# A change to a kernel

A Trainium2 kernel in raw Bass. Each change is traced through the code before it is run; then its result is given, and at the end why.

## The inputs

From the reference program:

~~~python
kernel_name = 'mk_macaron_d1_jaxref_r8_0dd04a'
~~~

The reference program's inputs, by name, type and shape:

~~~text
L0_attn_x: float32 [1, 2048, 128]
L0_attn_in_w: float32 [128, 512]
L0_attn_conv_w: float32 [256, 1, 4]
L0_attn_conv_b: float32 [256]
L0_attn_x_proj_w: float32 [256, 96]
L0_attn_dt_w: float32 [64, 256]
L0_attn_dt_b: float32 [256]
L0_attn_A_log: float32 [256, 16]
L0_attn_D: float32 [256]
L0_attn_out_w: float32 [256, 128]
L0_attn_norm_w: float32 [128]
L0_ffn_Wqkv: float32 [6, 128, 3072]
L0_ffn_q_scale: float32 [6, 64]
L0_ffn_k_scale: float32 [6, 64]
L0_ffn_Wo: float32 [6, 1024, 128]
L0_ffn_ln_g: float32 [6, 128]
L0_ffn_ln_b: float32 [6, 128]
L0_ffn_W1: float32 [6, 128, 682]
L0_ffn_b1: float32 [6, 682]
L0_ffn_W2: float32 [6, 341, 128]
L0_ffn_b2: float32 [6, 128]
~~~

## The kernel

This version passes the check below. Parts that the changes do not touch are left out, as marked.

~~~python
import numpy as np
import concourse.bass as bass
from concourse import mybir
from contextlib import ExitStack
F32 = mybir.dt.float32
F32R = mybir.dt.float32r
BF16 = mybir.dt.bfloat16
ALU = mybir.AluOpType
ACT = mybir.ActivationFunctionType
AX = mybir.AxisListType
L = 2048
D = 128
NT = 16
NL = 6
N = NT * NL
RAMP = 28
H = 16
UNITS = N // 4 + 1
CH = [(0, 128), (128, 128), (256, 85)]
EXP_LN = 6
TG = 8
P_G, P_B, P_B2, P_BA, P_BG = 0, 1, 2, 3, 6
NP = 9
M_NW, M_CB, M_D, M_CW, M_AL = 0, 1, 3, 5, 13
NM = 45
def build(nc, xT, consts, wqk, wvo, w1, w2, lpar, qks, mpar, in_w, xp_w, dt_w, out_w, out):
    ctx = ExitStack()
    with ctx:
        def sb(name, shape, dt=F32):
            return ctx.enter_context(nc.sbuf_tensor(name, shape, dt))
        def sem(name):
            return ctx.enter_context(nc.semaphore("s_" + name))
# ... lines 33 to 39 stand in the diff
        MP = sb("MP", [128, NM])
        TAB = sb("TAB", [128, TG, 4, 64])
        SS = sb("SS", [128, 2, 32])
        SL = sb("SL", [128, 2, 32])
        RN = sb("RN", [128, 2, 32])
        MX = sb("MX", [128, 2, 16])
        SM = sb("SM", [128, 2, 16])
        RI = sb("RI", [128, 2, 16])
        WH, WL = sb("WH", [128, 4096], F32R), sb("WL", [128, 4096], F32R)
        XH, XL = sb("XH", [128, 1536], F32R), sb("XL", [128, 1536], F32R)
        W1H, W1L = sb("W1H", [128, 682], F32R), sb("W1L", [128, 682], F32R)
        XNH, XNL = sb("XNH", [128, 512], F32R), sb("XNL", [128, 512], F32R)
        ARENA = sb("ARENA", [128, 33762])
        VT1 = sb("VT1", [128, 2048])
        MD = nc.dram_tensor("MD", (NL, 128, 2048), F32, kind="Internal").ap()
        EB = sb("EB", [128, 3])
        eps, lnb, eps2 = EB[:, 0:1], EB[:, 1:2], EB[:, 2:3]
        PS = ctx.enter_context(nc.psum_tensor("PS", [128, 4, 1024], F32))
        PSB = PS[:, :, :].rearrange("p s (h n) -> p (s h) n", h=2)
        top = [0]
        def take(n):
            top[0] += n
            assert top[0] <= 33762, top[0]
            return ARENA[:, top[0] - n:top[0]]
        def heads(ap, n=H):
            return ap.rearrange("p (h d) -> p h d", h=n)
        def bc(ap, n):
            return ap.unsqueeze(2).broadcast_to([128, ap.shape[1], n])
        def by_pairs(ap):
            return ap.rearrange("p (h t) -> p h t", h=8)
        def by_halves(ap):
            return ap.rearrange("p (s j k) -> p s j k", s=2, j=H)
        def tables(act):
            return act.add_instruction(mybir.InstLoadActFuncSet(
                name=nc.get_next_instruction_name(), act_func_set_id=EXP_LN, ins=[], outs=[]))
        A, B = take(L + 1), take(L + 1)
        WS, MS = take(2048), take(2048)
        W1 = take(682)
        W2 = [take(384) for _ in range(2)]
        pad = take(790)
        SQ = take(1024)
        QN, KN, QT = ([take(1024) for _ in range(2)] for _ in range(3))
        VT = (take(2048), VT1)
        T2 = take(1024)
        KT = [take(1280) for _ in range(2)]
        SB, P = (take(1024) for _ in range(2))
        OT4 = take(512)
        PTS = take(1024)
        HG = take(1536)
        V4 = [take(1536) for _ in range(2)]
        V3 = [take(512), take(512), pad[:, 0:512]]
        QKR = take(1280)
        VO0 = ARENA[:, 28354:30402]
        SX, RS, XC = HG[:, 0:512], HG[:, 512:1024], HG[:, 1024:1536]
        SXI, RSI = (SQ[:, 0:512], SQ[:, 512:1024], SQ[:, 0:512], SX), (T2[:, 0:512], T2[:, 512:1024], T2[:, 0:512], RS)
        top[0] = 0
        DB = [take(1024).rearrange("p (b t) -> p b t", b=2) for _ in range(2)]
        PR = [take(1024).rearrange("p (b t) -> p b t", b=2) for _ in range(2)]
        top[0] = 0
        hb = take(L)
        top[0] = 2 * (L + 1)
        MRS, MRH, HB = (take(L) for _ in range(3))
        XPW = take(192)
        assert top[0] <= 2 * (L + 1) + 6336
        top[0] = 2 * (L + 1) + 6336
        UC, RES, DL, DU = (take(2 * L).rearrange("p (c b t) -> p c b t", c=4, b=2) for _ in range(4))
        Y = DU
        ST = [take(1024).rearrange("p (b t) -> p b t", b=2) for _ in range(3)]
        BC = [take(1024) for _ in range(3)]
        CS = take(32)
        MW = take(256 + 256 + 256)
        DTW, OTW, DG = MW[0:65, 0:256], MW[:, 256:512], MW[:, 512:768]
        top[0] = 28354
        INW, SQX = take(512), take(1536)
        top[0] = 15554
        XCM = take(L)
        HR, SEL = WH[:, 0:L], WL[:, 0:32]
        NA = MP[:, M_AL:M_AL + 32]
        PSF = PS[:, :, :].rearrange("p s n -> p (s n)")
        SXT, RST, XCT = SQ[:, 0:512], SQ[:, 512:1024], T2[:, 0:512]
        def unit_tiles(u):
            return range(4 * u, 4 * u + 4) if u < UNITS - 2 else range(2 * u + N - 2 * UNITS, 2 * u + N - 2 * UNITS + 2)
        def unit(u):
            if u < UNITS - 2:
                return 512 * (u % 4), 512, slice(0, 512)
            o = 256 * (u - UNITS + 2)
            return 1536 + o, 256, slice(o, o + 256)
        const0_in, tab_in, const_in, out_put = (sem(n) for n in ("const0_in", "tab_in", "const_in", "out_put"))
        x_in = [sem(f"x_in{c}") for c in range(4)]
        ws_in = [sem(f"ws_in{g}") for g in range(2)]
        vo_in, mv_done, mv_ev, mv_put, mv_in, qk_in = (sem(n) for n in (
            "vo_in", "mv_done", "mv_ev", "mv_put", "mv_in", "qk_in"))
# ... lines 132 to 139 stand in the diff
        w_hi, w_lo = ([sem(f"{n}{g}") for g in ("q", "k", "va", "vb")] for n in ("w_hi", "w_lo"))
        q_done, k_done, va_done, vb_done = sem("q_done"), sem("k_done"), sem("va_done"), sem("vb_done")
        q_sq, k_sq, q_rot, k_rot, q_add, k_add, q_ss, k_ss = (sem(a + b) for b in (
            "_sq", "_rot", "_add", "_ss") for a in "qk")
        ss_max, ss_ln, rn_done, q_nrm, k_nrm, va_ev, vb_ev = (sem(n) for n in (
            "ss_max", "ss_ln", "rn_done", "q_nrm", "k_nrm", "va_ev", "vb_ev"))
        qT_done, kT_done, PT_done = (sem(n + "_done") for n in ("qT", "kT", "PT"))
        qT_ev, kT_ev, PT_ev, o_ev = (sem(n + "_ev") for n in ("qT", "kT", "PT", "o"))
        car_done, car_ev = sem("car_done"), sem("car_ev")
        S_done, mx_done, sub_done, exp_done, sm_done, ri_done = (sem(n + "_done") for n in (
            "S", "mx", "sub", "exp", "sm", "ri"))
        p_nrm, pv_done, oT_done, res_done = (sem(n) for n in ("p_nrm", "pv_done", "oT_done", "res_done"))
        f_mu, f_sq, f_var, f_ln, f_rs, f_xm, f_hi, f_lo, f_y, f_done = (
            sem("f_" + n) for n in ("mu", "sq", "var", "ln", "rs", "xm", "hi", "lo", "y", "done"))
        b_mul, b_add = sem("b_mul"), sem("b_add")
        f_hg, f_gelu, f_h = ([sem(f"f_{n}{j}") for j in range(3)] for n in ("hg", "gelu", "h"))
        w2_half, b2_half, x_half = sem("w2_half"), sem("b2_half"), sem("x_half")
        m_sel, m_na, m_neg, m_one = (sem("m_" + n) for n in ("sel", "na", "neg", "one"))
        m_mu, m_xc, m_sq, m_var, m_lnh, m_lnr, m_rh, m_rs, m_hb, m_xn, m_xs = (sem("m_" + n) for n in (
            "mu", "xc", "sq", "var", "lnh", "lnr", "rh", "rs", "hb", "xn", "xs"))
        m_u, m_g, m_c0, m_cv, m_uc, m_re, m_xp, m_xd, m_xh, m_xl = (sem("m_" + n) for n in (
            "u", "g", "c0", "cv", "uc", "re", "xp", "xd", "xh", "xl"))
        m_dt, m_min, m_ex, m_sp, m_dl, m_du, m_dw = (sem("m_" + n) for n in (
            "dt", "min", "ex", "sp", "dl", "du", "dw"))
        m_bc, m_bev, m_cs, m_pr, m_dg, m_y, m_yd, m_out, m_done = (sem("m_" + n) for n in (
            "bc", "bev", "cs", "pr", "dg", "y", "yd", "out", "done"))
        m_da, m_db, m_sc = ([sem(f"m_{n}{b}") for b in range(2)] for n in ("da", "db", "sc"))
        def mean_in(pe, r, c):
            if r == 0:
                pe.wait_ge(x_in[c], 16)
            else:
                pe.wait_ge(m_done, c + 1)
                if c < 2:
                    pe.wait_ge(m_bev, 63 + c)
                elif c == 2:
                    pe.wait_ge(m_sc[0], 64)
                    pe.wait_ge(m_sc[1], 64)
            nc.tensor.matmul(PS[:, c, 0:512], centre, X[:, 512 * c:512 * c + 512], start=True, stop=True).then_inc(i_mu, 1)
        def var_in(pe, r, c):
            pe.wait_ge(i_sq, 4 * r + c + 1)
            nc.tensor.matmul(PS[:, c, 512:1024], onesd, SXI[c], start=True, stop=True).then_inc(i_var, 1)
        def tensor_stack(pe, r):
            n0, c0, l0 = N * r, UNITS * r, NL * r
            def after_tile(eng, sem, n):
                if n >= 0:
                    eng.wait_ge(sem, n0 + min(n, N - 1) + 1)
            def after_chunk(eng, sem, c):
                if c >= 0:
                    eng.wait_ge(sem, c0 + min(c, N // 4 - 1) + 1)
            def project(n, g, slot, done):
                x = slice(128 * (n % 12), 128 * (n % 12) + 128)
# ... lines 191 to 311 left out
            def carry(n):
                if not 0 <= n < N or n % TG:
                    return
                prev = by_pairs(KT[(n - 1) % 2])
                if n == 0:
                    pe.wait_ge(pad_set, r + 1)
# ... lines 318 to 333 left out
            def score_masks(n, slot=3):
                for win in range(4):
                    pick = 32 * (n % NT == 0 and win == 0)
                    for par in range(2):
                        a, b = 64 * par, 64 * par + 64
                        nc.tensor.matmul(
                            PS[32 * win:32 * win + 32, slot, 512 * par:512 * par + 512], MK[a:b, pick:pick + 32],
                            MK[a:b, 64:128].unsqueeze(1).broadcast_to([64, 8, 64]), start=True, stop=False,
                            skip_group_check=True)
            def scores(n):
# ... lines 344 to 348 left out
                if n == 0:
                    pe.wait_ge(i_done, 4 * r + 4)
                    if r == 0:
                        pe.wait_ge(masks_set, 1)
# ... lines 353 to 399 left out
            def centre_product(u, bank):
                q0, w, o = unit(u)
                nc.tensor.matmul(PSB[:, bank, 0:w], centre, B[:, q0:q0 + w], start=True, stop=True).then_inc(f_mu, 1)
# ... lines 403 to 490 left out
            def finish_tiles():
                def tile(sem, n):
                    pe.wait_ge(sem, n0 + n + 1)
                def units(sem, u):
                    pe.wait_ge(sem, c0 + u + 1)
# ... lines 496 to 747 left out
        def scalar_stack(act, r):
# ... lines 749 to 839 left out
                if n == 1:
                    act.wait_ge(k_ss, n0 + 1)
                elif n:
                    act.wait_ge(q_ss, n0 + n + 1)
                act.activation(SQ if n > 1 else SB, PS[:, 0 if n > 1 else 1, :], ACT.Square).then_inc(k_sq, 1)
            def inverse_norms(n):
                if not 0 <= n < N:
                    return
                act.wait_ge(ss_max, n0 + n + 1)
                act.activation(SL[:, n % 2, :], SS[:, n % 2, :], ACT.Ln, scale=65536.0).then_inc(ss_ln, 1)
                if n >= 2:
                    act.wait_ge(q_nrm, n0 + n - 1)
                    act.wait_ge(k_nrm, n0 + n - 1)
                act.wait_ge(ss_ln, n0 + n + 1)
                act.activation(RN[:, n % 2, :], SL[:, n % 2, :], ACT.Exp, scale=-0.5, bias=lnb).then_inc(rn_done, 1)
            def v_evacuate_low(n, slot=2):
                if not 0 <= n < N:
                    return
                act.wait_ge(va_done, n0 + n + 1)
                if n >= 2:
                    act.wait_ge(v_in[n % 2], 256 * ((n0 + n) // 2))
                act.activation(VT[n % 2][:, 0:1024], PS[:, slot, :], ACT.Copy).then_inc(va_ev, 1)
                if n == 0:
                    v_evacuate_high(0, 1)
            def v_evacuate_high(n, slot=3):
                if not 0 <= n < N or n == 0 and slot == 3:
                    return
                act.wait_ge(vb_done, n0 + n + 1)
                if n >= 2:
                    act.wait_ge(v_in[n % 2], 256 * ((n0 + n) // 2))
                act.activation(VT[n % 2][:, 1024:2048], PS[:, slot, :], ACT.Copy).then_inc(vb_ev, 1)
            def q_evacuate(n, slot=2):
                if not 0 <= n < N:
                    return
                act.wait_ge(qT_done, n0 + n + 1)
                if n >= 2:
                    act.wait_ge(S_done, n0 + n - 1)
                act.activation(QT[n % 2], PS[:, slot, :], ACT.Copy).then_inc(qT_ev, 1)
            def k_evacuate(n, slot=1):
                if not 0 <= n < N:
                    return
                act.wait_ge(kT_done, n0 + n + 1)
                if n >= 2:
                    act.wait_ge(S_done, n0 + n - 1)
                if n >= 1:
                    act.wait_ge(car_ev, n0 + n)
                act.activation(by_pairs(KT[n % 2])[:, :, 32:160], by_pairs(PS[:, slot, :]), ACT.Copy).then_inc(kT_ev, 1)
            def carry_evacuate(n):
                if not 0 <= n < N:
                    return
                dst, prev = by_pairs(KT[n % 2])[:, :, 0:32], by_pairs(KT[(n - 1) % 2])[:, :, 128:160]
                if n >= 2:
                    act.wait_ge(S_done, n0 + n - 1)
                if n % TG == 0:
                    act.wait_ge(car_done, (n0 + n) // TG + 1)
                    act.activation(dst, by_pairs(PSB[:, 2 if n else 5, 0:256]), ACT.Copy, scale=fall).then_inc(car_ev, 1)
                else:
                    act.wait_ge(kT_ev, n0 + n)
                    act.activation(dst, prev, ACT.Copy).then_inc(car_ev, 1)
            def exponentials(n):
                if not 0 <= n < N:
                    return
                act.wait_ge(sub_done, n0 + n + 1)
                if n >= 1:
                    act.wait_ge(PT_done, n0 + n)
                else:
                    act.wait_ge(q_add, n0 + 2)
                act.activation(by_halves(P), SB.rearrange("p (j s k) -> p s j k", j=H, s=2), ACT.Exp,
                               scale=8.0).then_inc(exp_done, 1)
            def p_evacuate(n, slot=2):
                if not 0 <= n < N:
                    return
                act.wait_ge(PT_done, n0 + n + 1)
                if n >= 1:
                    act.wait_ge(pv_done, n0 + n)
                act.activation(PTS, PS[:, slot, :], ACT.Copy).then_inc(PT_ev, 1)
            def o_evacuate(n, bank=2):
                if not 0 <= n < N:
                    return
                act.wait_ge(pv_done, n0 + n + 1)
                if n >= 4:
                    act.wait_ge(oT_done, c0 + n // 4)
                act.activation(OT4[:, 128 * (n % 4):128 * (n % 4) + 128], PSB[:, bank, 0:128], ACT.Copy).then_inc(o_ev, 1)
            def square(u, bank):
                q0, w, x = unit(u)
                act.wait_ge(f_mu, c0 + u + 1)
                if u >= UNITS - 2:
                    act.wait_ge(k_ss, n0 + N)
                elif u:
                    act.wait_ge(f_y, c0 + u)
                sq = SX if u < UNITS - 2 else SXT[:, x]
                act.activation(sq, PSB[:, bank, 0:w], ACT.Square).then_inc(f_sq, 1)
            def ffn_square(x):
                if 0 <= x < N and x % 4 == 3:
                    square(x // 4, 3)
            def inverse_root(u, bank):
                q0, w, x = unit(u)
                rs = RS if u < UNITS - 2 else RST[:, x]
                act.wait_ge(f_var, c0 + u + 1)
                act.activation(rs, PSB[:, bank, 0:w], ACT.Ln, bias=eps).then_inc(f_ln, 1)
                act.wait_ge(f_ln, c0 + u + 1)
                act.activation(rs, rs, ACT.Exp, scale=-0.5).then_inc(f_rs, 1)
            def ffn_rsqrt(x):
                if 0 <= x < N and x % 4 == 3:
                    inverse_root(x // 4, 2)
            def high_part(u):
                q0, w, x = unit(u)
                xc = XC if u < UNITS - 2 else XCT[:, x]
# ... lines 948 to 983 left out
            if r == 0:
                act.wait_ge(eps_set, 1)
# ... lines 986 to 1155 left out
        def layer_tables(l, g):
            scale = QKR[:, (l - 1) * 256:l * 256] if l else QKS[:, :]
            nc.vector.tensor_tensor(
                TAB[:, g, :, :], tab0[:, 256 * g:256 * g + 256].rearrange("p (a b) -> p a b", a=4),
                scale.rearrange("p (a b) -> p a b", a=4), ALU.mult).then_inc(tab_set, 1)
        def vector_stack(dve, r):
# ... lines 1162 to 1183 left out
            def table(n, j):
                return TAB[:, n % TG, j, :].rearrange("p (s d) -> p s d", s=2).unsqueeze(1).broadcast_to([128, H, 2, 32])
            def q_rotate1(n):
# ... lines 1187 to 1189 left out
                dve.wait_ge(tab_set, TG * (l0 + n // NT) + n % TG + 1)
# ... lines 1191 to 1209 left out
            def k_rotate2(n):
# ... lines 1211 to 1218 left out
                if n % NT >= NT - TG and n // NT + 1 < NL:
                    dve.wait_ge(k_rot, n0 + n + 1)
                    dve.wait_ge(qk_in, 16 * (r + 1))
                    layer_tables(n // NT + 1, n % TG)
# ... lines 1223 to 1263 left out
            def unit_residual(u, bank):
                q0, w, x = unit(u)
                dve.wait_ge(oT_done, c0 + u + 1)
                nc.vector.tensor_tensor(B[0:64, q0:q0 + w], PSB[0:64, bank, 0:w], A[0:64, q0:q0 + w], ALU.add)
                nc.vector.tensor_tensor(B[64:128, q0 + 1:q0 + w + 1], PSB[64:128, bank, 0:w], A[64:128, q0 + 1:q0 + w + 1],
# ... lines 1269 to 1281 left out
            def half_input(u):
# ... lines 1283 to 1285 left out
                nc.vector.scalar_tensor_tensor(X[0:64, q0:q0 + w], B[0:64, q0:q0 + w], 0.5, X[0:64, q0:q0 + w],
                                               ALU.mult, ALU.add)
                nc.vector.scalar_tensor_tensor(X[64:128, q0:q0 + w], B[64:128, q0 + 1:q0 + w + 1], 0.5,
# ... lines 1289 to 1297 left out
                par, h = LP[:, l * NP:(l + 1) * NP], HG[0:fn, 512 * j + x.start:512 * j + x.stop]
                dve.wait_ge(f_gelu[j], c0 + u + 1)
                nc.vector.scalar_tensor_tensor(h, PSF[0:fn, 512 * bank:512 * bank + w], par[0:fn, P_BA + j:P_BA + j + 1], h,
                                               ALU.add, ALU.mult).then_inc(f_h[j], 1)
            def gate0(x):
                if 0 <= x < N and x % 4 == 3:
                    gate(x // 4, 0, 2 * 2)
            def gate1(x):
                if 0 <= x < N and x % 4 == 3:
                    gate(x // 4, 1, 2 * 3)
            def gate2(x):
                if 0 <= x < N and x % 4 == 3:
                    gate(x // 4, 2, 2 * 1)
            def low_part(u):
                q0, w, x = unit(u)
                dve.wait_ge(f_hi, c0 + u + 1)
                nc.vector.tensor_tensor(XNL[:, x], XCT[:, x], XNH[:, x].bitcast(F32), ALU.subtract).then_inc(f_lo, 1)
            def half_output(u, bank):
                q0, w, x = unit(u)
                b2 = LP[:, (NL - 1) * NP + P_B2:(NL - 1) * NP + P_B2 + 1]
                dve.wait_ge(f_y, c0 + u + 1)
                dve.wait_ge(b2_half, 1)
                dve.wait_ge(x_half, 5 * r + u - 4 * (NL - 1) + 1)
                if u >= UNITS - 2:
                    nc.vector.tensor_scalar(X[:, q0:q0 + w], PSB[:, bank, 0:w], b2, None, ALU.add, ALU.bypass).then_inc(f_done, 1)
                    return
                nc.vector.scalar_tensor_tensor(X[0:64, q0:q0 + w], PSB[0:64, bank, 0:w], b2[0:64, :],
                                               X[0:64, q0:q0 + w], ALU.add, ALU.add)
                nc.vector.scalar_tensor_tensor(X[64:128, q0:q0 + w], PSB[64:128, bank, 0:w], b2[64:128, :],
                                               X[64:128, q0:q0 + w], ALU.add, ALU.add).then_inc(f_done, 1)
            def ffn_residual(x):
                if not 0 <= x < N or x % 4 != 3:
                    return
                c = x // 4
                l, q0 = c // 4, 512 * (c % 4)
                if l == NL - 1:
                    half_output(c, 3)
                    return
                par = LP[:, l * NP:(l + 1) * NP]
                dve.wait_ge(f_y, c0 + c + 1)
                nc.vector.scalar_tensor_tensor(A[0:64, q0:q0 + 512], PSB[0:64, 3, :], par[0:64, P_B2:P_B2 + 1],
                                               B[0:64, q0:q0 + 512], ALU.add, ALU.add)
                nc.vector.scalar_tensor_tensor(A[64:128, q0 + 1:q0 + 513], PSB[64:128, 3, :],
                                               par[64:128, P_B2:P_B2 + 1], B[64:128, q0 + 1:q0 + 513],
                                               ALU.add, ALU.add).then_inc(f_done, 1)
                if c % 4 == 3:
                    w1_low(l + 1)
                    if l + 1 == NL - 1:
                        dve.wait_ge(w2_in[1], 16 * (3 * r + 3))
                        nc.vector.tensor_scalar(W2[1], W2[1], 0.5, None, ALU.mult, ALU.bypass).then_inc(w2_half, 1)
            nc.vector.memset(A[64:128, 0:1], 0.0)
# ... lines 1349 to 1362 stand in the diff
                    dve.wait_ge(mv_done, t + 1)
                    nc.vector.tensor_copy(MS[:, 1024 * t:1024 * t + 1024], PS[:, 3, :]).then_inc(mv_ev, 1)
            for s in range(114):
                if s == 18 + 2:
                    scale_in(3)
                    if r == 0:
# ... lines 1369 to 1374 stand in the diff
                k_rotate2(s - 19)
                k_sums(s - 19)
                row_sums(s - 21)
                floor_sums(s - 19)
                gate0(s - 24)
                gate1(s - 24)
                gate2(s - 24)
                q_rotate1(s - 18)
                q_rotate2(s - 18)
                q_sums(s - 18)
                fold_bias(s - 20)
                ffn_residual(s - 24)
                row_max(s - 20)
                ffn_normalise(s - 23)
                subtract_max(s - 20)
                k_rotate1(s - 18)
            u = UNITS - 3
            k_rotate2(95)
            k_sums(95)
            floor_sums(95)
            residual(91)
            row_sums(93)
            row_max(94)
            subtract_max(94)
            normalise(u, 3)
            half_input(u)
            row_sums(94)
            row_max(95, 0)
            subtract_max(95, 0)
            row_sums(95)
            gate(u, 1, 0)
            gate(u, 2, 2)
            gate(u, 0, 4)
            unit_residual(u + 1, 7)
            half_input(u + 1)
            half_output(u, 3)
            normalise(u + 1, 4)
            low_part(u + 1)
            if r == 0:
                keep_centred(dve, 0, 1)
                keep_centred(dve, 1, 3)
            unit_residual(u + 2, 7)
            half_input(u + 2)
            normalise(u + 2, 4)
            low_part(u + 2)
            if r == 0:
                keep_centred(dve, 2, 5)
            gate(u + 1, 0, 0)
            gate(u + 1, 1, 1)
            gate(u + 1, 2, 3)
            gate(u + 2, 0, 6)
            gate(u + 2, 1, 7)
            gate(u + 2, 2, 2)
            half_output(u + 1, 5)
            half_output(u + 2, 4)
        def keep_centred(dve, c, bank):
            dve.wait_ge(m_mu, c + 1)
            if c == 3:
                dve.wait_ge(m_sq, 4)
            nc.vector.tensor_copy(XCM[:, 512 * c:512 * c + 512], PSB[:, bank, :]).then_inc(m_xc, 1)
        def vector_mamba(dve):
            chunks = [slice(512 * c, 512 * c + 512) for c in range(4)]
            def scaled(c):
                dve.wait_ge(m_rh, 1 + (c == 3))
                dve.wait_ge(m_xc, c + 1)
                nc.vector.scalar_tensor_tensor(hb[:, chunks[c]], XCM[:, chunks[c]], MP[:, M_NW:M_NW + 1], MRH[:, chunks[c]],
                                               ALU.mult, ALU.mult).then_inc(m_hb, 1)
            def taps(c):
                for k in range(3):
                    for b in (1, 0):
                        i = 6 * c + 2 * k + 1 - b
                        if k:
                            dve.wait_ge(m_cv, i - 1)
                        else:
                            dve.wait_ge(m_c0, 2 * c + 2 - b)
                        e = 3 - k if c == 0 else 0
                        t0 = 2048 * b + 512 * c + k - 3
                        nc.vector.scalar_tensor_tensor(
                            UC[:, c, b, e:512], PSF[:, t0 + e:t0 + 512], MP[:, M_CW + 4 * b + k:M_CW + 4 * b + k + 1],
                            UC[:, c, b, e:512], ALU.mult, ALU.add).then_inc(m_cv, 1)
            for c in range(3):
                scaled(c)
            keep_centred(dve, 3, 3)
            taps(0)
            scaled(3)
            for c in range(1, 4):
                taps(c)
            def keep_ranks(c):
                dve.wait_ge(m_xp, c + 1)
                nc.vector.tensor_copy(HB[0:64, chunks[c]], PSB[0:64, 4 + c, :]).then_inc(m_xd, 1)
            def low_ranks(c):
                dve.wait_ge(m_xh, c + 1)
                nc.vector.tensor_tensor(HR[96:128, chunks[c]], PSB[64:96, 4 + c, :], HR[64:96, chunks[c]].bitcast(F32),
                                        ALU.subtract).then_inc(m_xl, 1)
            def bounded(c):
                dve.wait_ge(m_dt, c + 1)
                nc.vector.tensor_scalar(DL[:, c, :, :], PSB[:, 2 * c:2 * c + 2, :], 20.0, None,
                                        ALU.min, ALU.bypass).then_inc(m_min, 1)
            def step(c):
                dve.wait_ge(m_sp, c + 1)
                nc.vector.tensor_tensor(DL[:, c, :, :], PSB[:, 2 * c:2 * c + 2, :], DL[:, c, :, :], ALU.max).then_inc(m_dl, 1)
            def input_step(c):
# ... lines 1477 to 1483 stand in the diff
            for b in range(2):
                last = nc.vector.tensor_scalar(DG[:, 128 * b:128 * b + 128], ident, MP[:, M_D + b:M_D + b + 1], None,
                                               ALU.mult, ALU.bypass)
            last.then_inc(m_dg, 1)
            low_ranks(0)
            keep_ranks(1)
            low_ranks(1)
            keep_ranks(2)
            bounded(0)
            low_ranks(2)
            keep_ranks(3)
            bounded(1)
            low_ranks(3)
            bounded(2)
            step(0)
            bounded(3)
            for c in range(1, 4):
                step(c)
            input_step(2)
            input_step(3)
            def drive(k):
                if k:
                    dve.wait_ge(m_bc, k + 1)
                else:
                    dve.wait_ge(m_bev, 1)
                if k in (0, 16):
                    dve.wait_ge(m_du, k // 16 + 1)
                elif k in (32, 48):
                    dve.wait_ge(m_dw, k // 16 - 1)
                if k >= 2:
                    dve.wait_ge(m_sc[0], k - 1)
                if k % 4 == 3:
                    dve.wait_ge(m_sc[1], k - 1)
                    nc.vector.tensor_tensor(DB[k % 2], DU[:, k // 16, :, :],
                                            PSB[:, 2 * (k % 2):2 * (k % 2) + 1, :].broadcast_to([128, 2, 512]),
                                            ALU.mult).then_inc(m_db[0], 1)
                else:
                    nc.vector.tensor_tensor(DB[k % 2][:, 0, :], DU[:, k // 16, 0, :], PSB[:, 2 * (k % 2), :],
                                            ALU.mult).then_inc(m_db[0], 1)
            def scan(k, b):
                h, n = k // 16, k % 16
                dve.wait_ge(m_da[b], k + 1)
                if b == 0 or k % 4 == 3:
                    dve.wait_ge(m_db[0], k + 1)
                else:
                    dve.wait_ge(m_db[1], k + 1 - (k + 1) // 4)
                if b == 0 and k >= 3:
                    dve.wait_ge(m_pr, k - 2)
                    if k < 51:
                        dve.wait_ge(m_cs, k - 2)
# ... lines 1534 to 1561 left out
        def pool_stack(pool, r):
# ... lines 1563 to 1625 left out
            if r == 0:
                nc.gpsimd.memset(V3[2], 0.0)
                nc.gpsimd.memset(KT[1], 0.0).then_inc(pad_set, 1)
# ... lines 1629 to 1631 left out
            if r == 1:
# ... lines 1633 to 1635 left out
                nc.gpsimd.memset(KT[1], 0.0).then_inc(pad_set, 1)
# ... lines 1637 to 1693 left out
                    pool.wait_ge(m_dw, k // 16 - 1)
                if k >= 2:
                    pool.wait_ge(m_sc[1], k - 1)
                nc.gpsimd.tensor_tensor(DB[k % 2][:, 1, :], DU[:, k // 16, 1, :], BC[k % 3][:, 0:512], ALU.mult).then_inc(m_db[1], 1)
            def read_out(k):
                pool.wait_ge(m_sc[0], k + 1)
                pool.wait_ge(m_sc[1], k + 1)
                if k >= 2:
                    pool.wait_ge(m_y, k - 1)
                c = BC[k % 3][:, 512:1024].unsqueeze(1).broadcast_to([128, 2, 512])
                nc.gpsimd.tensor_tensor(PR[k % 2], ST[k % 3], c, ALU.mult).then_inc(m_pr, 1)
            drive(0)
            for k in range(64):
                if k < 63:
                    drive(k + 1)
                read_out(k)
        def sync_stack(sp, r):
            n0, c0, l0 = N * r, UNITS * r, NL * r
            def load_projection(l):
                for g in range(2):
                    s = slice(1024 * g, 1024 * g + 1024)
                    sp.dma_start(WS[:, s], wqk[l, :, s]).then_inc(ws_in[g], 16)
            def load_down(l):
                sp.dma_start(W2[l % 2], w2[l]).then_inc(w2_in[l % 2], 16)
            def load_up(l):
                sp.dma_start(W1, w1[l]).then_inc(w1_in, 16)
            def put_merged(l):
                sp.wait_ge(mv_ev, 2 * l + 2)
                sp.dma_start(MD[l], MS).then_inc(mv_put, 16)
            def load_merged(l):
                sp.dma_start(MS, MD[l]).then_inc(mv_in, 16)
            def spread(n, a):
                p, c = slice(32 * a, 32 * a + 32), slice(512 * a, 512 * a + 512)
                for j in range(4):
                    dst = V4[n % 2][p, 512 * j:512 * j + 512] if j < 3 else V3[n % 3][p, :]
                    sp.dma_start(dst, VT[n % 2][32 * j:32 * j + 32, c]).then_inc(v_in[n % 2], 16)
            def spread_values(n):
                if n == 0 and r == 0:
                    sp.wait_ge(mv_done, 2)
                if n >= 2:
                    sp.wait_ge(pv_done, n0 + n - 1)
                sp.wait_ge(vb_ev, n0 + n + 1)
                for a in (2, 3):
                    spread(n, a)
                sp.wait_ge(va_ev, n0 + n + 1)
                for a in (0, 1):
                    spread(n, a)
            if r == 1:
                load_projection(0)
                sp.wait_ge(mv_put, 16 * NL)
# ... lines 1744 to 1753 stand in the diff
            for l in range(2):
                load_down(l)
            if r == 1:
                sp.wait_ge(m_out, 4)
            sp.dma_start(QKR, qks[:, 256:NL * 256]).then_inc(qk_in, 16)
            for n in range(N):
                spread_values(n)
                l, T = divmod(n, NT)
                if r == 0 and n == 0:
                    put_merged(0)
                if l + 1 < NL and T == 2:
                    for g in range(2):
                        sp.wait_ge(w_lo[g], l0 + l + 1)
                    if r == 0:
                        sp.dma_start(WS, wvo[l + 1]).then_inc(vo_in, 16)
                    else:
                        load_projection(l + 1)
                        for g in range(2, 4):
                            sp.wait_ge(w_lo[g], l0 + l + 1)
                        load_merged(l + 1)
                if l + 1 < NL and T == 10 and r == 0:
                    sp.wait_ge(mv_done, 2 * l + 4)
                    load_projection(l + 1)
                    put_merged(l + 1)
                if l + 1 < NL and T == 12:
                    sp.wait_ge(w1_lo, l0 + l + 1)
                    if r == 0:
                        sp.wait_ge(b_add, l + 1)
                    load_up(l + 1)
                if 1 <= l < NL - 1 and T == 13:
                    sp.wait_ge(f_y, c0 + 4 * l)
                    load_down(l + 1)
        block = ctx.enter_context(nc.Block())
        @block.sync
        def _(sp):
            sp.dma_start(C[:, 0:512], consts[:, 0:512]).then_inc(const0_in, 16)
            for c in range(4):
                sp.dma_start(X[:, 512 * c:512 * c + 512], xT[:, 512 * c:512 * c + 512]).then_inc(x_in[c], 16)
            sync_stack(sp, 0)
            sp.wait_ge(pv_done, N - 1)
            sp.dma_start(INW, in_w).then_inc(inw_in, 16)
            sp.wait_ge(f_done, UNITS)
            for a, b in ((XPW, xp_w), (DTW, dt_w), (OTW, out_w)):
                sp.dma_start(a, b).then_inc(mw_in, 16)
            sp.wait_ge(m_g, 8)
            sp.wait_ge(m_xs, 4)
            sp.wait_ge(m_hb, 4)
            sp.wait_ge(m_dt, 4)
            sync_stack(sp, 1)
            for u, a, b in ((UNITS - 3, 0, 1536), (UNITS - 2, 1536, 1792), (UNITS - 1, 1792, 2048)):
# ... lines 1804 to 1806 left out
        @block.scalar
        def _(act):
            scalar_stack(act, 0)
            act.wait_ge(f_done, UNITS)
            scalar_mamba(act)
            scalar_stack(act, 1)
        @block.tensor
        def _(pe):
            tensor_stack(pe, 0)
            pe.wait_ge(f_done, UNITS)
            tensor_mamba(pe)
            tensor_stack(pe, 1)
        @block.vector
        def _(dve):
            vector_stack(dve, 0)
            dve.wait_ge(f_done, UNITS)
            vector_mamba(dve)
            vector_stack(dve, 1)
        @block.gpsimd
        def _(pool):
            nc.gpsimd.memset(eps, 1e-5)
            nc.gpsimd.memset(eps2, 1e-10)
            nc.gpsimd.memset(lnb, float(8 * np.log(2.0))).then_inc(eps_set, 1)
            pool_stack(pool, 0)
            pool.wait_ge(f_done, UNITS)
            pool_mamba(pool)
            pool_stack(pool, 1)
def shape_constants():
    half = np.arange(0, 64, 2, dtype=np.float32)
    inv = (np.float32(1.0) / np.float32(10000.0) ** (half / np.float32(64))).astype(np.float64)
    base = ((half + 0.4 * 64) / (1.4 * 64)).astype(np.float64)
    two = lambda a, b: np.concatenate([a, b], 1)
    tabs = []
    for g in range(TG):
        pos = 128 * g + np.arange(128, dtype=np.float64)[:, None]
        ang, decay = pos * inv, base ** ((pos - 64 * TG) / 16)
        cos, sin = np.cos(ang), np.sin(ang)
        tabs += [two(cos, cos) * two(decay, decay), two(-sin, sin) * two(decay, decay),
                 two(cos, cos) / two(decay, decay), two(-sin, sin) / two(decay, decay)]
    m = np.zeros((128, 128))
    c, s, g = np.cos(128 * TG * inv), np.sin(128 * TG * inv), base ** (4 * TG)
    for o in (0, 64):
        for d in range(32):
            a, b = o + d, o + 32 + d
            m[a, a] = m[b, b] = c[d] * g[d]
            m[b, a] = s[d] * g[d]
            m[a, b] = -s[d] * g[d]
    i, j = np.arange(32)[:, None], np.arange(64)[None, :]
    ok = (i <= j) & (j <= i + 32)
    pick = np.zeros((64, 64))
    pick[np.arange(64), np.arange(64)] = 1
# ... lines 1858 to 1864 stand in the diff
    a = {k: np.asarray(v) for k, v in inputs.items()}
    f = {k[len("L0_ffn_"):]: v for k, v in a.items() if k.startswith("L0_ffn_")}
    m = {k[len("L0_attn_"):]: v for k, v in a.items() if k.startswith("L0_attn_")}
    consts = shape_constants()
    wq = f["Wqkv"]
    wqk = wq[:, :, :2048]
    wv = wq[:, :, 2048:].reshape(NL, 128, 8, 2, 64).transpose(0, 3, 2, 4, 1)
    wo = f["Wo"].reshape(NL, 8, 2, 64, 128).transpose(0, 2, 1, 3, 4)
    wvo = np.stack([w.reshape(NL, 4, 2, 2, 64, 128).transpose(0, 3, 4, 2, 1, 5) for w in (wv, wo)], 3).reshape(NL, 128, 2048)
    w2 = np.zeros((NL, 384, 128), wq.dtype)
    w2[:, :341] = f["W2"]
    w2 = w2.reshape(NL, 3, 128, 128).transpose(0, 2, 1, 3).reshape(NL, 128, 384)
    lpar = np.zeros((128, NL, NP), wq.dtype)
    lpar[:, :, P_G], lpar[:, :, P_B], lpar[:, :, P_B2] = f["ln_g"].T, f["ln_b"].T, f["b2"].T
    for j, (f0, fn) in enumerate(CH):
        lpar[:fn, :, P_BA + j] = f["b1"][:, f0:f0 + fn].T
        lpar[:fn, :, P_BG + j] = f["b1"][:, 341 + f0:341 + f0 + fn].T
    swap = np.r_[32:64, 0:32]
    qs, ks = f["q_scale"], f["k_scale"]
    qks = np.stack([qs, qs[:, swap], ks, ks[:, swap]], 1).reshape(1, NL * 256)
    qks = np.ascontiguousarray(np.broadcast_to(qks, (128, NL * 256)))
    mpar = np.zeros((128, NM), wq.dtype)
    mpar[:, M_NW] = m["norm_w"]
    for b in range(2):
        s = slice(128 * b, 128 * b + 128)
        mpar[:, M_CB + b], mpar[:, M_D + b] = m["conv_b"][s], m["D"][s]
        mpar[:, M_CW + 4 * b:M_CW + 4 * b + 4] = m["conv_w"][s, 0]
        mpar[:, M_AL + 16 * b:M_AL + 16 * b + 16] = m["A_log"][s]
    def halves(w):
        return w.reshape(2, 128, -1).transpose(1, 0, 2).reshape(128, -1)
    arrays = {
        "xT": m["x"][0].T, "consts": consts, "wqk": wqk, "wvo": wvo, "w1": f["W1"], "w2": w2,
        "lpar": lpar.reshape(128, NL * NP), "qks": qks, "mpar": mpar, "in_w": m["in_w"],
        "xp_w": halves(m["x_proj_w"]), "dt_w": np.concatenate([m["dt_w"], m["dt_b"][None]], 0), "out_w": halves(m["out_w"]),
    }
    nc = _bacc.Bacc("TRN2", target_bir_lowering=False, num_devices=1, dynamic_dma_scratch_size=1024)
    args = []
    for k in list(arrays):
        v = np.ascontiguousarray(arrays.pop(k))
        arrays[f"in_{k}"] = v
        args.append(nc.dram_tensor(f"in_{k}", v.shape, mybir.dt.from_np(v.dtype), kind="ExternalInput").ap())
    args.append(nc.dram_tensor("out_0", (128, L), F32, kind="ExternalOutput").ap())
    build(nc, *args)
    r = _run(nc, [arrays], core_ids=[0])
    return np.ascontiguousarray(r.results[0]["out_0"].T).reshape(1, L, D)
~~~

## The check

Each version is built for the chip and then run in the instruction-level simulator with its race detector on. The run must end, and the outputs must be finite and agree with the reference within bounds. A version can fail by a data race, a semaphore race, a deadlock, NaN or inf, wrong values, a read of memory that it has not written, or a refusal by the build. The simulator fills memory that was never written with NaN and refuses most reads of bytes that still belong to an earlier tile.

## Change 1, to the kernel above

~~~diff
--- before.py
+++ after.py
@@ -33,7 +33,7 @@
         X = sb("X", [128, L])
         C = sb("C", [128, 512 + 2048 + 128 + 1])
         ident, onesd, centre, conv_m = (C[:, 128 * i:128 * i + 128] for i in range(4))
-        tab0, fall = C[:, 512:2560], C[:, 2688:2689]
+        tab0, fall = C[:, 640:2688], C[:, 2688:2689]
         MK = sb("MK", [128, 128], BF16)
         LP = sb("LP", [128, NL * NP])
         QKS = sb("QKS", [128, 256])
@@ -132,8 +132,8 @@
         w2_in = [sem(f"w2_in{i}") for i in range(2)]
         w1_in, inw_in, mw_in = sem("w1_in"), sem("inw_in"), sem("mw_in")
         v_in = [sem(f"v_in{i}") for i in range(2)]
-        eps_set, pad_set, masks_set, edge_set, tab_set = (sem(n) for n in (
-            "eps_set", "pad_set", "masks_set", "edge_set", "tab_set"))
+        eps_set, pad_set, masks_set, late_in, tab_set = (sem(n) for n in (
+            "eps_set", "pad_set", "masks_set", "late_in", "tab_set"))
         i_mu, i_sq, i_var, i_ln, i_rs, i_done = (sem("i_" + n) for n in (
             "mu", "sq", "var", "ln", "rs", "done"))
         x_hi, x_lo, w1_hi, w1_lo = (sem(n) for n in ("x_hi", "x_lo", "w1_hi", "w1_lo"))
@@ -1349,14 +1349,14 @@
             if r == 0:
                 dve.wait_ge(const0_in, 16)
                 dve.wait_ge(tab_in, 32)
-                nc.vector.tensor_copy(MK[:, :], C[:, 2560:2688]).then_inc(masks_set, 1)
-                for g in range(TG):
+                nc.vector.tensor_copy(MK[:, :], C[:, 512:640]).then_inc(masks_set, 1)
+                for g in range(4):
                     layer_tables(0, g)
             scale_in(0)
             scale_in(1)
             if r == 1:
                 gate_out(dve, 3)
-            nc.vector.memset(B[64:128, 0:1], 0.0).then_inc(edge_set, 1)
+            nc.vector.memset(B[64:128, 0:1], 0.0)
             scale_in(2)
             if r == 0:
                 for t in range(2):
@@ -1369,6 +1369,11 @@
                         dve.wait_ge(const_in, 32)
                         b2 = LP[:, (NL - 1) * NP + P_B2:(NL - 1) * NP + P_B2 + 1]
                         nc.vector.tensor_scalar(b2, b2, 0.5, None, ALU.mult, ALU.bypass).then_inc(b2_half, 1)
+                if s == 18 + 3:
+                    if r == 0:
+                        dve.wait_ge(late_in, 16)
+                    for g in range(4, TG):
+                        layer_tables(0, g)
                 if s == 18 + 4:
                     w1_low(0)
                 residual(s - 23)
@@ -1477,7 +1482,7 @@
                 dve.wait_ge(m_dl, 4)
                 nc.vector.tensor_tensor(DU[:, c, :, :], DL[:, c, :, :], UC[:, c, :, :], ALU.mult).then_inc(m_dw, 1)
             keep_ranks(0)
-            for g in range(TG):
+            for g in range(4):
                 layer_tables(0, g)
             dve.wait_ge(m_na, 1)
             nc.vector.tensor_scalar(NA, NA, -1.0, None, ALU.mult, ALU.bypass).then_inc(m_neg, 1)
@@ -1744,10 +1749,11 @@
                 load_merged(0)
             else:
                 sp.dma_start(WS[:, 0:1024], wqk[0, :, 0:1024]).then_inc(ws_in[0], 16)
-                sp.dma_start(C[:, 512:2689], consts[:, 512:2689]).then_inc(tab_in, 16)
+                sp.dma_start(C[:, 512:1664], consts[:, 512:1664]).then_inc(tab_in, 16)
                 sp.dma_start(QKS[:, :], qks[:, 0:256]).then_inc(tab_in, 16)
                 sp.dma_start(WS[:, 1024:2048], wqk[0, :, 1024:2048]).then_inc(ws_in[1], 16)
                 sp.dma_start(VO0, wvo[0]).then_inc(vo_in, 16)
+                sp.dma_start(C[:, 1664:2689], consts[:, 1664:2689]).then_inc(late_in, 16)
                 for a, b in ((LP[:, :], lpar), (MP[:, :], mpar)):
                     sp.dma_start(a, b).then_inc(const_in, 16)
             load_up(0)
@@ -1858,7 +1864,7 @@
     mask = np.where(np.concatenate([ok, ok & (j >= 32)], 0), 0, -1e30)
     masks = [np.concatenate([x, x], 0) for x in (pick, mask)]
     eye, mean = np.eye(128), np.full((128, 128), 1 / 128)
-    return np.concatenate([eye, mean, eye - mean, m] + tabs + masks + [np.tile(base, 4)[:, None] ** (4 * TG)], 1).astype(np.float32)
+    return np.concatenate([eye, mean, eye - mean, m] + masks + tabs + [np.tile(base, 4)[:, None] ** (4 * TG)], 1).astype(np.float32)
 def kernel(**inputs):
     import concourse.bacc as _bacc
     from concourse.bass_utils import run_bass_kernel_spmd as _run
~~~

### Trace

1. The hunks, in order.
- Line 33: `tab0` becomes `C[:, 640:2688]`. `fall` stays at `C[:, 2688:2689]`.
- Line 132: semaphore `edge_set` is replaced by `late_in`.
- Line 1349: the `MK` copy reads `C[:, 512:640]`, four tables are built instead of eight, and the increment on the `B[64:128, 0:1]` memset goes.
- Line 1369: at `s == 21` the Vector queue waits `late_in` 16 (r = 0 only) and builds tables 4..7.
- Line 1477: the mamba section builds tables 0..3 only.
- Line 1744: the load of `C[:, 512:2689]` is cut into `512:1664` on `tab_in` and `1664:2689` on `late_in`, the second issued after `VO0`.
- Line 1858: masks come before tabs in the host constants.

2. Host layout against device slices. `eye, mean, eye - mean, m` fill 0..511. `masks` is two blocks of [128, 64], so 512..639. `tabs` is 8 × 4 × 64 = 2048 columns, so 640..2687. The last column is 2688. `MK`, `tab0` and `fall` match this, and the width of 2689 equals 512 + 2048 + 128 + 1. The layout is consistent.

3. Does the early DMA cover the early tables? `layer_tables(0, g)` reads `tab0[:, 256g:256g+256]`. For g = 3 that is C columns 640 + 768 .. 640 + 1024 = 1408..1663. `C[:, 512:1664]` covers that and the masks. `dve.wait_ge(tab_in, 32)` still counts two DMAs, the C part and `QKS`, 16 each, and 32 is the full total. Closed.

4. Do the late tables arrive before use? Tables 4..7 read 1664..2687, all inside the late DMA. The wait at s = 21 precedes them. The first rotation of tile 4 is `q_rotate1(s - 18)` at s = 22. At s = 21 only tile 3 is rotated, with table 3 and `tab_set` needed at 4.

5. `tab_set` counts. The wait is `TG * (l0 + n // NT) + n % TG + 1`. In r = 0, tile 3 needs 4, given by the first four. Tile 4 needs 5, given by the first increment at s = 21. Layer 1 tables start in `k_rotate2(8)` at s = 27, after all eight. For r = 1, l0 = 6: layers 0..5 of r = 0 gave 48, mamba gives 52, s = 21 gives 56. Tile 0 needs 49, tile 3 needs 52, tile 7 needs 56. The numbers hold.

6. Could tables 4..7 in r = 1 overwrite live slots? Slots `TAB[:, 4..7]` last served tiles 92..95 of r = 0. The mamba part starts after `f_done` reaches UNITS, by which point those tiles have been consumed. Tiles 0..3 of r = 1 use slots 0..3 only. No conflict appears.

7. The removed `edge_set`. Its increment sat on the memset of `B[64:128, 0:1]`. No printed line waits on it. The first reader of that column would be PE in `centre_product(0)`, which reads `B[:, q0:q0 + w]` after residual writes made later on the Vector queue. Queue order alone is not completion of the earlier write, but the residual path has further Vector instructions and semaphores between. `residual` itself is left out, so nothing is concluded against this removal.

8. Who else reads the late region? Columns 1664..2688 hold tables 4..7 and also `fall`, column 2688. `fall` was loaded under `tab_in` before; now only `late_in` covers it. Its printed reader is on ScalarE, in `carry_evacuate`: `act.activation(dst, by_pairs(PSB[:, 2 if n else 5, 0:256]), ACT.Copy, scale=fall)`. The branch is `n % TG == 0`, which includes n = 0 in r = 0.

9. Which waits stand before that read at n = 0? `S_done` is skipped (n < 2). `act.wait_ge(car_done, 1)` is the only one printed there. `car_done` comes from PE's `carry(0)`, which waits `pad_set`, with further lines left out. `late_in` is a new name, so every wait on it must be in the diff, and the only one is on the Vector queue at s = 21. The question is whether `carry_evacuate(0)` comes after that wait by a chain.

10. Following the chain. The 32 carried columns of `KT[0]` are part of the keys for `scores(0)`, whose completion is `S_done` 1. The Vector queue runs `row_max(s - 20)` at s = 20, that is `row_max(0)`, and then `subtract_max(0)`. Both need the scores of tile 0. The `late_in` wait is at s = 21, one trip later in the same in-order stream. So the carry of tile 0 must be evacuated before the Vector engine can reach the `late_in` wait. The wait cannot order the `fall` read; the dependency runs the other way.

11. Could another DMA's semaphore order it? The late DMA is issued after `VO0`, so `vo_in`, and `mv_done` behind it, give nothing. `const_in` belongs to two DMAs issued afterwards on the same queue. The Trainium skill's DMA page says completion is not FIFO per issuing engine and that a later DMA's full count says nothing about an earlier one's other engines. So a `const_in` wait at s = 20 does not order the read of column 2688 either.

12. How the old code closed it: the Vector queue waited `tab_in` 32 before the first `masks_set` increment and before all tables, and PE and ScalarE work on tile 0 follows from those. After the change the same chain covers only columns up to 1663.

13. What would the read return? If the DMA has landed the value is right. The bytes ahead of it are about 4 MB, roughly a dozen microseconds at HBM rate, while tile 0 also waits for input normalisation, projection and rotation, so the value may well be present. If it had not landed, the read would find memory that the kernel has not written. Either way the write and the read are unordered.

14. Later reads of `fall` at n = 8, 16, ... lie behind `S_done` of tile n - 2, at least 7. That is behind Vector work on tile 4 and up, after s = 21, so those are ordered.

15. Weighing. Layout, table counts and slots hold. The fault is the first `fall` read by ScalarE against the DMA of `C[:, 1664:2689]`, unordered on every schedule because the sole `late_in` wait lies downstream of that read. A wrong value depends on timing; the missing order does not. The forecast is a data race reported at `carry_evacuate(0)` in the first round.

Verdict before the run: it fails with a data race (chance of passing: 13 in 100).

### Result

The version failed with a data race.

~~~text
RaceCondition: Single-core race (core 0)
READ(C) without proper synchronization with prior op WRITE(C) that updates s_late_in to 16, but this READ only waited on s_late_in >= 0. The prior op is SDMA packets on HWDGE queue of SP (qSPDynamicHW) engines 0,1,2,3,4,5,6,7,8,9,10,11,12,13,14,15 (#10 on engine 0).
Prior Instruction I-62 :  SP DMACopy out=[dt.float32@C_set+1664:[[2689, 128], [1, 1025]]] in=[dt.float32@in_consts_set+1664:[[2689, 128], [1, 1025]]] queue=qSPDynamicHW mode=Copy oob_is_err=True cce_op=AluOpType.bypass single_packet=False ant_dge_precooked=True  update:S[s_late_in]+=16
Current Instruction I-3908 : ACT Activation wait:S[s_car_done]>=1 out=[dt.float32@ARENA_set+20674:[[33762, 128], [160, 8], [1, 32]]] in=[dt.float32@PS_set+2560:[[4096, 128], [1, 256]], 0, dt.float32@C_set+2688:[[2689, 128], [1, 1]], 0] func=ActivationFunctionType.Copy  update:S[s_car_ev]++1
~~~

## Trying a fix

Steps 8 to 10 of the trace found this fault: I-3908 reads `C` column 2688 (`fall`) with only `s_car_done` >= 1, while I-62 writes it and raises `s_late_in` to 16. ScalarE needs its own `late_in` wait before the n = 0 read; a Vector wait at s = 21 comes too late.

~~~diff
--- before.py
+++ after.py
@@ -893,4 +893,6 @@
                 if n % TG == 0:
                     act.wait_ge(car_done, (n0 + n) // TG + 1)
+                    if r == 0 and n == 0:
+                        act.wait_ge(late_in, 16)
                     act.activation(dst, by_pairs(PSB[:, 2 if n else 5, 0:256]), ACT.Copy, scale=fall).then_inc(car_ev, 1)
                 else:
~~~

The full count of 16 on `late_in` now precedes the first read of `fall`, and later reads follow it on the same queue. No printed wait stands before the late DMA in the first branch of SP, so the new wait should not deadlock. No count or space changes. The split load, late tables and mask order stay. The remaining risk is a hidden second fault, such as the dropped `edge_set` increment or a reader of the late columns in a left-out line. Chance of passing: 88 in 100.

The patched version passed the check.

The run confirms the order for this read of `fall` and shows no other fault in the simulator; the patched version was not run on a chip. The patch cures the fault and keeps the split. The try says that ScalarE needs its own `late_in` wait, which is too strict: a chain from a `late_in` wait on another engine, placed before this read, would also order it. It gives up ScalarE running past that carry before the late load lands. The forecast's "first branch of SP" is wrong: the load stands under `else:`, while `if r == 1:` holds `sp.wait_ge(mv_put, 16 * NL)`. No hunk was tested alone.

## Why change 1 failed

The deciding rule is on the DMA page of the Trainium skill: only the full 16 on a DMA's semaphore means that all its data landed, so a reader needs a wait from which that landing follows, directly or through a chain. Before the change, `dve.wait_ge(tab_in, 32)` covered column 2688 ahead of `masks_set` and the tables; the chain on to ScalarE is likely, partly through left-out lines.

On a chip. The same order is missing there and the carry could be scaled by stale bytes; whether timing hides this is not run.

The trace in hindsight. The forecast was right, with the right cause. Steps 8 and 9 decided it. Two steps are loose, and neither changes the verdict. Step 4 says that at s = 21 only tile 3 is rotated, but `k_rotate2(s - 19)` also works on tile 2 there, whose table is among the first four. Step 11 states the DMA page's rule too widely: the page gives it for a later DMA on one engine after an earlier one on 16, while `LP`, `MP` and the late part of `C` all span 128 partitions. Its conclusion does not need that rule, because the `const_in` wait at s = 20 is on the Vector queue and no printed line places it before the ScalarE read. Step 10 rests partly on left-out lines, since the body of `row_max` and most of that of `scores` are not printed; step 12's old chain is likewise inferred. Step 13's timing is an estimate, not run; its sum recounts to about 4 MB. The patched version passed without `edge_set` and with the split tables, so the simulator found no fault where steps 3 to 7 looked.

To carry over. When a DMA is split and part of it moves to a new semaphore, list every slice that falls in the later part, down to single columns, and find on each reading engine a wait from which the landing of that part follows, directly or through a chain, before the first read.
